# A change to a kernel

A Trainium2 kernel in raw Bass. Each change is traced through the code before it is run; then its result is given, and at the end why.

## The inputs

The reference program's inputs, by name, type and shape:

~~~text
L0_attn_x: float32 [8, 512, 128]
L0_attn_Wq: float32 [1024, 128]
L0_attn_Wk: float32 [1024, 128]
L0_attn_Wv: float32 [1024, 128]
L0_attn_Wo: float32 [128, 1024]
L0_attn_bo: float32 [128]
L0_attn_q_scale: float32 [16, 1, 64]
L0_attn_k_scale: float32 [16, 1, 64]
L0_ffn_proj_w: float32 [8, 128]
L0_ffn_proj_b: float32 [8]
L0_ffn_expert_bias: float32 [8]
L0_ffn_fc1_w: float32 [8, 256, 128]
L0_ffn_fc1_b: float32 [8, 256]
L0_ffn_fc2_w: float32 [8, 128, 256]
L0_ffn_fc2_b: float32 [8, 128]
L0_ffn_sh1_w: float32 [512, 128]
L0_ffn_sh1_b: float32 [512]
L0_ffn_sh2_w: float32 [128, 512]
L0_ffn_sh2_b: float32 [128]
L0_c: float32 [8, 128]
L0_wmod: float32 [128, 768]
~~~

## The kernel

This version passes the check below. Parts that the changes do not touch are left out, as marked.

~~~python
from contextlib import ExitStack
import concourse.bass as bass
from concourse import mybir
P = 128
ALU = mybir.AluOpType
ACT = mybir.ActivationFunctionType
AX = mybir.AxisListType
F32 = mybir.dt.float32
F32R = mybir.dt.float32r
I32 = mybir.dt.int32
U32 = mybir.dt.uint32
LN_EPS = 1e-5
# ... lines 13 to 20 left out
def after(engine, semaphore, value):
    if not (isinstance(value, int) and value <= 0):
        engine.wait_ge(semaphore, value)
def rsqrt_guess(nc, out, half, x, done):
    nc.vector.tensor_scalar(half, x, -0.5, None, ALU.mult)
    nc.vector.tensor_scalar(out.bitcast(I32), x.bitcast(I32), -0.5, RSQRT_MAGIC, ALU.mult, ALU.add).then_inc(done, 1)
def rsqrt_newton(nc, pool, out, half, tmp, c15, step, done):
    for k in range(3):
        if k:
            pool.wait_ge(step, done + 4 * k)
        nc.gpsimd.tensor_tensor(tmp, out, out, ALU.mult).then_inc(step, 1)
        pool.wait_ge(step, done + 4 * k + 1)
        nc.gpsimd.tensor_tensor(tmp, tmp, half, ALU.mult).then_inc(step, 1)
        pool.wait_ge(step, done + 4 * k + 2)
        nc.gpsimd.tensor_tensor(tmp, tmp, c15, ALU.add).then_inc(step, 1)
        pool.wait_ge(step, done + 4 * k + 3)
        nc.gpsimd.tensor_tensor(out, out, tmp, ALU.mult).then_inc(step, 1)
NEWTON_OPS = 12
def adaln_attention_moe(nc, x, Wq, Wk, Wv, Wo, bo, q_scale, k_scale, proj_w, proj_b, expert_bias,
                        fc1_w, fc1_b, fc2_w, fc2_b, sh1_w, sh1_b, sh2_w, sh2_b, c, wmod, out):
    B, N, C = x.shape
    H, DH = q_scale.shape[0], q_scale.shape[2]
    E, EH = fc1_b.shape
    SH = sh1_b.shape[0]
    NT = N // P
    HP = H // 2
# ... lines 47 to 53 left out
    with ExitStack() as whole:
        whole.enter_context(nc.allow_non_contiguous_dma(reason="a few small vectors go on partitions"))
        def alloc(scope):
            def sb(name, shape, dt=F32):
                return scope.enter_context(nc.sbuf_tensor(name, shape, dt))
            def pb(name, shape=(P, 512)):
                return scope.enter_context(nc.psum_tensor(name, list(shape), F32))
            def sem(name):
                return scope.enter_context(nc.semaphore(name))
            return sb, pb, sem
        sb, pb, sem = alloc(whole)
# ... lines 65 to 73 left out
        bank = [pb(f"bank{i}") for i in range(3)]
# ... lines 75 to 81 left out
        TILES = SH // P + E * (EH // P)
        SHT = SH // P
# ... lines 84 to 87 left out
        gate_rows = free[:, 0:E * N].rearrange("p (e n) -> p e n", e=E)
        y_sum, yT = free[:, E * N:(E + 1) * N], free[:, (E + 1) * N:(E + 2) * N]
# ... lines 90 to 95 left out
        def high_h2(q):
            cols = slice(q * N, (q + 1) * N)
            nc.scalar.activation(h2_h[:, cols], h2_all[:, cols], ACT.Copy).then_inc(s_h2h, 1)
        def low_h2(pool, q):
            pool.wait_ge(s_h2h, q + 1)
            cols = slice(q * N, (q + 1) * N)
            nc.gpsimd.tensor_tensor(h2_l[:, cols], h2_all[:, cols], h2_h[:, cols].bitcast(F32),
                                    ALU.subtract).then_inc(s_h2l, 1)
        with ExitStack() as scope:
# ... lines 105 to 139 left out
            def aggregate(dve, count):
# ... lines 141 to 144 left out
                nc.vector.tensor_scalar(var_eps[:], mean_var[:, :, 1], LN_EPS, None, ALU.add).then_inc(ve_done, 1)
                nc.vector.tensor_scalar(neg_mean[:], mean_var[:, :, 0], -1.0, None, ALU.mult).then_inc(nm_done, 1)
# ... lines 147 to 149 left out
            def inverse_std(pool, count):
# ... lines 151 to 154 left out
                nc.gpsimd.tensor_tensor(ln_shift[:], neg_mean[:], rstd[:], ALU.mult).then_inc(shift_done, 1)
# ... lines 156 to 162 left out
            with ExitStack() as scope0:
# ... lines 164 to 187 left out
                with nc.Block() as block:
                    @block.sync
                    def _(sp):
                        for n, w in enumerate((Wq, Wk, Wv)):
                            sp.dma_start(raw[:, n], w.rearrange("(r p) c -> p r c", p=P)).then_inc(s_w[n], 16)
                            if n == 0:
                                sp.dma_start(x1_all[:, 0:NT], x_tok[:, 0:NT]).then_inc(x0_in, 16)
                        sp.dma_start(raw_o[:], Wo).then_inc(s_w[3], 16)
                        sp.dma_start(bo_col[:], bo.rearrange("(c o) -> c o", o=1)).then_inc(s_small, 16)
                        sp.dma_start(sh2b_col[:], sh2_b.rearrange("(c o) -> c o", o=1)).then_inc(s_small, 16)
# ... lines 198 to 202 left out
                        sp.dma_start(projT[:], proj_w.rearrange("e c -> c e")).then_inc(s_small, 16)
                        sp.dma_start(projb_row[:], proj_b.partition_broadcast(P)).then_inc(s_small, 16)
                        sp.dma_start(ebias_row[:], expert_bias.partition_broadcast(P)).then_inc(s_small, 16)
                        sp.wait_ge(s_small, 9 * 16)
                        sp.dma_start(x1_all[:, NT:], x_tok[:, NT:]).then_inc(x_in, 16)
                    @block.gpsimd
                    def _(pool):
                        nc.gpsimd.memset(ident[:], 0.0).then_inc(s_ident, 1)
                        pool.wait_ge(s_ident, 1)
                        nc.gpsimd.affine_select(out=ident[:], in_=ident[:], compare_op=ALU.not_equal, fill=1.0,
                                                base=0, pattern=[[-1, P]], channel_multiplier=1).then_inc(s_ident, 1)
# ... lines 214 to 239 left out
                    def _(act):
# ... lines 241 to 244 left out
                        for j in range(8):
                            act.wait_ge(s_wt, j + 1)
                            nc.scalar.activation(weight_part((wqkv_h, wo_h), j // 2, j % 2), bank[j][:],
                                                 ACT.Copy).then_inc(s_wh, 1)
# ... lines 249 to 252 left out
                    def _(dve):
                        dve.wait_ge(s_exp, 1)
                        nc.vector.tensor_scalar(eT[:], eT[:], 1.0, None, ALU.add).then_inc(s_silu, 1)
# ... lines 256 to 258 left out
                        nc.vector.tensor_tensor(siluT[:], eT[:], cT[:], ALU.mult).then_inc(s_silu, 1)
# ... lines 260 to 273 left out
                        nc.vector.tensor_copy(mod_sb[:], bank[0][:, 0:6 * B]).then_inc(s_mc, 1)
# ... lines 275 to 279 left out
                        for k, v in enumerate((GA, GB)):
                            nc.vector.tensor_scalar(signT[:, k], mod_sb[:, v * B:(v + 1) * B], 0.0, 2.0,
                                                    ALU.is_ge, ALU.mult).then_inc(s_mc, 1)
                            nc.vector.scalar_tensor_tensor(out=clampT[:, k], in0=mod_sb[:, v * B:(v + 1) * B],
                                                           scalar=-1.0, in1=mod_sb[:, v * B:(v + 1) * B],
                                                           op0=ALU.mult, op1=ALU.max).then_inc(s_mc, 1)
# ... lines 286 to 288 left out
                        for k, v in enumerate((GA, GB)):
                            nc.vector.scalar_tensor_tensor(out=modT[:, v], in0=signT[:, k], scalar=-1.0,
                                                           in1=clampT[:, k], op0=ALU.add, op1=ALU.mult).then_inc(s_mc, 1)
# ... lines 292 to 295 left out
            hT_h = sb("hT_h", [P, N], F32R)
            hT_l = sb("hT_l", [P, N], F32R)
# ... lines 298 to 303 left out
            probs = sb("probs", [P, 4, N])
# ... lines 305 to 308 left out
            inv_row = sb("inv_row", [P, 2, N])
            oT = sb("oT", [P, N])
            oT_h = sb("oT_h", [P, HP, N], F32R)
            oT_l = sb("oT_l", [P, HP, N], F32R)
            h1_out = sb("h1_out", [P, N])
            m_out = sb("m_out", [P, N])
            mod1 = sb("mod1", [P, 2])
            mod2 = sb("mod2", [P, 4])
            S_BANK, O_BANK, PJ_BANK = bank[0:3], bank[5], bank[6]
            FRONT_BANKS = bank[0:7] + bank[0:1]
            XT_BANK = M_BANK = bank[7]
# ... lines 320 to 364 left out
            def over_batches(engine, batch):
                batch(0)
                with engine.Fori(1, LAST) as b:
                    batch(b)
                batch(LAST)
# ... lines 370 to 390 left out
            with nc.Block() as block:
                @block.sync
                def _(sp):
                    sp.wait_ge(av_step, NT * HP * B)
                    sp.dma_start(raw_up[:, 0:SHT], sh1_w.rearrange("(r p) c -> p r c", p=P)).then_inc(s_shared, 16)
                    sp.dma_start(raw_down[:, 0:SHT], sh2_w.rearrange("c (r h) -> c r h", h=P)).then_inc(s_shared, 16)
                    sp.dma_start(raw_up[:, SHT:], fc1_w.rearrange("e (r p) c -> p (e r) c", p=P)).then_inc(s_up, 16)
                    sp.dma_start(raw_down[:, SHT:].rearrange("p (e r) h -> p e (r h)", e=E),
                                 fc2_w.rearrange("e c h -> c e h")).then_inc(s_down, 16)
                @block.tensor
                def _(pe):
                    def project(w, hp, wb, t, front=None):
# ... lines 403 to 406 left out
                        cols = slice(hp % HP * P, (hp % HP + 1) * P)
                        toks = slice(t * P, (t + 1) * P)
                        nc.tensor.matmul(o, hT_h[:, toks], wqkv_h[:, :, cols], start=True, stop=False)
                        nc.tensor.matmul(o, hT_h[:, toks], wqkv_l[:, :, cols], start=False, stop=False)
                        nc.tensor.matmul(o, hT_l[:, toks], wqkv_h[:, :, cols], start=False,
# ... lines 412 to 424 left out
                    def scores(u, hp, pair):
# ... lines 426 to 429 left out
                        toks = slice(pair * P, (pair + 1) * P)
                        own = parts[:, hp % 2]
                        for q, k in ((QH, KH), (QH, KL), (QL, KH)):
                            for head in range(2):
                                rows = slice(head * DH, (head + 1) * DH)
                                last = nc.tensor.matmul(s_bank(hp, 2 * pair + head)[:], own[rows, q, toks], own[rows, k],
# ... lines 436 to 438 left out
                    def transpose_probs(u, pair):
# ... lines 440 to 443 left out
                        for head in range(2):
                            for j in range(NT):
                                for half in range(2):
                                    rows = slice(half * DH, (half + 1) * DH)
                                    at = (NT * head + j) * DH
                                    last = nc.tensor.transpose(T2[:, half, at:at + DH],
                                                               probs[rows, (2 * pair + head) % 4, j * P:(j + 1) * P],
                                                               ident[rows, rows])
# ... lines 452 to 460 left out
                    def weigh_values(u, hp, j):
# ... lines 462 to 465 left out
                        for head in range(2):
                            rows = slice(head * DH, (head + 1) * DH)
                            cols = slice(2 * P + head * DH, 2 * P + (head + 1) * DH)
                            last = nc.tensor.matmul(O_BANK[rows, :], qkv[:, hp % 4, j, cols],
# ... lines 470 to 495 left out
                    def router(b, *free):
# ... lines 497 to 499 left out
                        for t in range(NT):
                            last = nc.tensor.matmul(M_BANK[:, t * E:(t + 1) * E], m_out[:, t * P:(t + 1) * P], projT[:],
# ... lines 502 to 552 left out
                    def batch(b):
                        for hp in range(HP):
                            slot(b, hp)
# ... lines 556 to 561 left out
                    over_batches(pe, batch)
# ... lines 563 to 571 left out
                def _(act):
                    def copy_projection(w, hp, t, bank=PJ_BANK):
                        act.wait_ge(pj_ready, NT * w + t + 1)
                        after(act, av_step, NT * (w - 4) + t + 1)
                        nc.scalar.activation(qkv[:, hp % 4, t], bank[:, 0:3 * P], ACT.Copy).then_inc(pj_copied, 1)
# ... lines 577 to 579 left out
                    def high_q(w, hp):
                        act.wait_ge(qt_ready, w + 1)
                        after(act, s_ready, S_TILES * (w - 1))
                        nc.scalar.activation(parts[:, hp % 2, QH], XT_BANK[:], ACT.Copy,
                                             scale=qk_scale[:, hp % HP:hp % HP + 1]).then_inc(qh_done, 1)
                    def high_k(w, hp):
                        act.wait_ge(kt_ready, w + 1)
                        nc.scalar.activation(parts[:, hp % 2, KH], XT_BANK[:], ACT.Copy).then_inc(kh_done, 1)
# ... lines 588 to 594 left out
                    def copy_transposed(u, hp, pair):
                        act.wait_ge(t_ready, NT * u + pair + 1)
                        nc.scalar.activation(pair_tiles(hp, pair), t_pair, ACT.Copy).then_inc(t_act, 1)
                    def copy_inverse(u, hp):
                        act.wait_ge(r_ready, u + 1)
                        after(act, o_done, u - 1)
                        nc.scalar.activation(inv_row[:, hp % 2], XT_BANK[:], ACT.Copy).then_inc(r_copied, 1)
# ... lines 602 to 617 left out
                    def keep_h2(b):
                        act.wait_ge(h2_done, b + 1)
                        nc.scalar.activation(h2_all[:, bass.ts(b, N)], m_out[:], ACT.Copy).then_inc(h2_kept, 1)
# ... lines 621 to 650 left out
                    def batch(b):
                        for hp in range(HP):
                            slot(b, hp)
# ... lines 654 to 661 left out
                    over_batches(act, batch)
# ... lines 663 to 674 left out
                def _(dve):
# ... lines 676 to 685 left out
                    def low_q(w, hp):
                        dve.wait_ge(qh_done, w + 1)
                        nc.vector.scalar_tensor_tensor(out=parts[:, hp % 2, QL], in0=XT_BANK[:],
                                                       scalar=qk_scale[:, hp % HP:hp % HP + 1],
                                                       in1=parts[:, hp % 2, QH].bitcast(F32), op0=ALU.mult,
# ... lines 691 to 707 left out
                    def normalise(u, hp):
# ... lines 709 to 711 left out
                        nc.vector.tensor_tensor(oT[:], O_BANK[:], inv_row[:, hp % 2], ALU.mult).then_inc(o_done, 1)
                    def take_mod(dst, cols, b, done, free):
                        after(dve, *free)
                        for k, v in enumerate(cols):
                            last = nc.vector.tensor_copy(dst[:, k:k + 1], modT[:, v, bass.ts(b, 1)])
                        last.then_inc(done, 1)
                    def split_h1(b, t):
                        dve.wait_ge(h1_done, b + 1)
                        after(dve, pj_ready, NT * (HP * b - 1) + t + 1)
                        toks = slice(t * P, (t + 1) * P)
# ... lines 722 to 725 left out
                    def add_y(b, k):
# ... lines 727 to 731 left out
                        nc.vector.scalar_tensor_tensor(out=m_out[:], in0=M_BANK[:], scalar=mod2[:, 0:1], in1=m_out[:],
                                                       op0=ALU.mult, op1=ALU.add).then_inc(y_more, 1)
                    def residual(b):
                        dve.wait_ge(yT_ready, b + 1)
                        rows = x1_all[:, bass.ts(b, NT)]
                        nc.vector.tensor_tensor(rows, M_BANK[:].rearrange("p (t c) -> p t c", t=NT), rows,
                                                ALU.add).then_inc(x1_done, 1)
                    def logits(b):
                        dve.wait_ge(z_ready, b + 1)
                        rows = z_all[:, bass.ts(b, NT)]
                        nc.vector.tensor_tensor(rows, M_BANK[:, 0:NT * E].rearrange("p (t e) -> p t e", t=NT),
                                                projb_row[:].unsqueeze(1).to_broadcast([P, NT, E]), ALU.add).then_inc(z_done, 1)
# ... lines 744 to 754 left out
                    def norm_first(b, hp, pair):
                        rows = norm_of(b, hp)
                        if rows and pair == 1:
                            stats_there(dve, rows[1])
                        if not is_const(b, LAST) and (hp, pair) in ((5, 1), (5, 2), (5, 3), (6, 0)):
                            split_h1(b + 1, (pair - 1) % NT)
                    def norm_last(b, hp, pair):
                        rows = norm_of(b, hp)
                        if rows and pair == 0:
                            tile_stats(rows[0])
                            if hp == H1T_HP - 1:
                                take_mod(mod1, (CA, SA), b + 1, mod1_done, (h1_done, b + 1))
                        if rows and pair == 1:
                            aggregate(dve, rows[1])
                            guess_std(dve, rows[1])
# ... lines 770 to 798 left out
                    def batch(b):
                        for hp in range(HP):
                            slot(b, hp)
# ... lines 802 to 809 left out
                    over_batches(dve, batch)
# ... lines 811 to 823 left out
                def _(pool):
                    def square_projection(w, hp, t):
# ... lines 826 to 829 left out
                        nc.gpsimd.tensor_tensor(sq[:, t], qk, qk, ALU.mult).then_inc(sq_done, 1)
                    def normalise_qk(w, hp):
# ... lines 832 to 835 left out
                        for part in range(2):
                            rows = qkv[:, hp % 4, :, part * P:(part + 1) * P].rearrange("p t (n d) -> p t n d", d=DH)
                            by = scale[:, :, 2 * part:2 * part + 2].unsqueeze(3).to_broadcast([P, NT, 2, DH])
                            nc.gpsimd.tensor_tensor(rows, rows, by, ALU.mult).then_inc(qn_done, 1)
                    def widen(u, hp):
# ... lines 841 to 843 left out
                        nc.gpsimd.tensor_tensor(inv_wide[:], src.unsqueeze(3).to_broadcast([P, NT, 2, DH]),
                                                c1.unsqueeze(2).unsqueeze(3).to_broadcast([P, NT, 2, DH]),
                                                ALU.mult).then_inc(wide_done, 1)
                    def split_o(u, hp):
                        pool.wait_ge(o_done, u + 1)
                        nc.gpsimd.tensor_tensor(oT_h[:, hp % HP], oT[:], c1.to_broadcast([P, N]), ALU.mult).then_inc(oh_done, 1)
# ... lines 850 to 873 left out
                    def batch(b):
                        for hp in range(HP):
                            slot(b, hp)
# ... lines 877 to 879 left out
                    over_batches(pool, batch)
# ... lines 881 to 890 left out
        with ExitStack() as scope:
            sb, pb, sem = alloc(scope)
            ROUTE = TT * E
            SPAN = ROUTE // P
            assert ROUTE % P == 0 and P % E == 0
            up_h = sb("up_h", [P, TILES, P], F32R)
            up_l = sb("up_l", [P, TILES, P], F32R)
            down_h = sb("down_h", [P, TILES, P], F32R)
            down_l = sb("down_l", [P, TILES, P], F32R)
            up_bias = sb("up_bias", [P, TILES])
            SPANS = P // E
            PER_ROWS = 32 // E
            b2_span = sb("b2_span", [P, PER_ROWS, C])
            gatesT = sb("gatesT", [P, ROUTE])
            shared = h2_all
            act_out = sb("act_out", [P, 4, N])
            hid_h = sb("hid_h", [P, 4, N], F32R)
            hid_l = sb("hid_l", [P, 4, N], F32R)
# ... lines 909 to 911 left out
            scratch_rows = gate_scratch.rearrange("(t e) k -> e t k", e=E)
            with ExitStack() as scope2:
# ... lines 914 to 936 left out
                def rt_tile(name, shape=(P, TT, E), dt=F32):
# ... lines 938 to 951 left out
                rev = rt_tile("rev", (P, E))
                rev_i = rt_tile("rev_i", (P, E), I32)
                ones = rt_tile("ones", (P, ROUTE))
                apart = rt_tile("apart", (P, P), I32)
                span_of = rt_tile("span_of", (P, PER_ROWS), I32)
                own_span = rt_tile("own_span", (P, PER_ROWS))
# ... lines 958 to 974 left out
                ROUNDS = SHT - 1
                FREE_CHUNKS = 2
                assert SEARCHES % ROUNDS == 0 and SEARCHES // ROUNDS <= B - FREE_CHUNKS
                TOP = 2 * (SEARCHES - 1)
                assert TOP + 2 == BITS
                def by_place(tile):
                    return tile[:].rearrange("p h (t e) -> p t h e", e=E)
                def in_pairs(tile):
                    return tile[:].rearrange("p (t h) e -> p t h e", h=SPAN)
                def weight_group(j):
                    low, high, raw = (up_l, up_h, raw_up) if j % 2 == 0 else (down_l, down_h, raw_down)
                    k = 4 * (j // 2)
                    flat = [w[:, k:k + 4].rearrange("p r c -> p (r c)") for w in (low, high)]
                    return flat[0], flat[1], weight_full[:, j % 2], raw[:, k:k + 4]
                GROUPS, FIRST_GROUPS = 2 * TILES // 4, 2 * SHT // 4
                assert GROUPS - FIRST_GROUPS == B
                weight_full = sb("weight_full", [P, 2, N])
                def group_bank(j):
                    return bank[j] if j < FIRST_GROUPS else bank[3]
                LAG2 = 3
                TURN_BANK, FIN_BANK, STATE_BANK, COUNT_BANK = bank[4:8]
# ... lines 996 to 998 left out
                H2_BANK, Y2_BANK = bank[0:2], bank[2]
                def chunks(engine, chunk):
# ... lines 1001 to 1004 left out
                with nc.Block() as block:
                    @block.sync
                    def _(sp):
                        sp.dma_start(up_bias[:, 0:SHT], sh1_b.rearrange("(r p) -> p r", p=P)).then_inc(s_bias, 16)
                        sp.dma_start(up_bias[:, SHT:], fc1_b.rearrange("e (r p) -> p (e r)", p=P)).then_inc(s_bias, 16)
                        for t in range(SPANS):
                            sp.dma_start(b2_all[t * E:(t + 1) * E, :], fc2_b).then_inc(s_bias2, 16)
                        sp.wait_ge(s_bias, 32)
                        sp.wait_ge(s_bias2, 16 * SPANS)
                    @block.gpsimd
                    def _(pool):
                        nc.gpsimd.iota(rev_i[:], pattern=[[-1, E]], base=E, channel_multiplier=0).then_inc(consts, 1)
                        nc.gpsimd.memset(ones[:], 1.0).then_inc(consts, 1)
                        pool.wait_ge(consts, 2)
                        nc.gpsimd.affine_select(out=earlier[:], in_=ones[:, 0:P], compare_op=ALU.is_gt, fill=0.0,
                                                base=0, pattern=[[1, P]], channel_multiplier=-1).then_inc(consts, 1)
                        nc.gpsimd.iota(apart[:], pattern=[[1, P]], base=P, channel_multiplier=-1).then_inc(consts, 1)
                        nc.gpsimd.iota(span_of[:], pattern=[[-E, PER_ROWS]], base=P, channel_multiplier=1).then_inc(consts, 1)
# ... lines 1023 to 1026 left out
                        def chunk(c):
                            for k in range(SHT):
                                n = SHT * c + k
                                pool.wait_ge(hi2_done, n + 1)
                                nc.gpsimd.tensor_tensor(hid_l[:, k], act_out[:, k], hid_h[:, k].bitcast(F32),
# ... lines 1032 to 1039 left out
                        pool.wait_ge(s_bias2, 16 * SPANS)
                        for j in range(PER_ROWS):
                            last = nc.gpsimd.tensor_tensor(b2_span[:, j], b2_all[:], own_span[:, j:j + 1].to_broadcast([P, C]),
                                                           ALU.mult)
                        last.then_inc(b2_made, 1)
                    @block.tensor
                    def _(pe):
# ... lines 1047 to 1065 left out
                        def up(c, k):
                            after(pe, gelu2_done, SHT * c + k - 1)
                            if k == 0:
                                pe.wait_ge(s_h2l, c + 1)
                            cols = bass.ts(c, N)
                            nc.tensor.matmul(H2_BANK[k % 2][:], up_h[:, k], h2_h[:, cols], start=True, stop=False)
                            nc.tensor.matmul(H2_BANK[k % 2][:], up_l[:, k], h2_h[:, cols], start=False, stop=False)
                            nc.tensor.matmul(H2_BANK[k % 2][:], up_h[:, k], h2_l[:, cols], start=False,
                                             stop=True).then_inc(up2_ready, 1)
                        def down(c, k):
                            if k == 0:
                                after(pe, shared_kept, c)
                            pe.wait_ge(lo2_done, SHT * c + k + 1)
                            nc.tensor.matmul(Y2_BANK[:], down_h[:, k], hid_h[:, k], start=(k == 0), stop=False)
                            nc.tensor.matmul(Y2_BANK[:], down_l[:, k], hid_h[:, k], start=False, stop=False)
                            nc.tensor.matmul(Y2_BANK[:], down_h[:, k], hid_l[:, k], start=False,
                                             stop=(k == SHT - 1)).then_inc(down2_done, 1)
                        def chunk(c, first_count=None):
                            for k in range(SHT):
# ... lines 1085 to 1087 left out
                                if k >= LAG2:
                                    down(c, k - LAG2)
                                elif not first_chunk(c):
                                    down(c - 1, SHT + k - LAG2)
# ... lines 1092 to 1109 left out
                        for k in range(SHT - LAG2, SHT):
                            down(B - 1, k)
                    @block.scalar
                    def _(act):
                        nc.scalar.activation(t1[:], z_all[:], ACT.Exp, scale=-1.0).then_inc(s_sig, 1)
                        def high_group(j):
# ... lines 1116 to 1118 left out
                            nc.scalar.activation(full, group_bank(j)[:], ACT.Copy).then_inc(s_wh, 1)
                            nc.scalar.activation(hi, group_bank(j)[:], ACT.Copy).then_inc(s_wh, 1)
                        def keep(c):
                            act.wait_ge(down2_done, SHT * (c + 1))
                            nc.scalar.activation(shared[:, bass.ts(c, N)], Y2_BANK[:], ACT.Copy).then_inc(shared_kept, 1)
                        def chunk(c):
                            for k in range(SHT):
                                n = SHT * c + k
# ... lines 1127 to 1130 left out
                                nc.scalar.activation(act_out[:, k], H2_BANK[k % 2][:], ACT.Gelu,
# ... lines 1132 to 1134 left out
                                nc.scalar.activation(hid_h[:, k], act_out[:, k], ACT.Copy).then_inc(hi2_done, 1)
# ... lines 1136 to 1145 left out
                    def _(dve):
# ... lines 1147 to 1152 left out
                        def spread(row):
                            return row[:].unsqueeze(2).to_broadcast([P, TT, E])
# ... lines 1155 to 1162 left out
                        link(nc.vector.tensor_scalar(apart[:], apart[:], E - 1, None, ALU.bitwise_and))
                        link(nc.vector.tensor_scalar(same[:], apart[:], 0.0, None, ALU.is_equal))
                        link(nc.vector.tensor_tensor(earlier[:], earlier[:], same[:], ALU.mult))
                        link(nc.vector.tensor_scalar(span_of[:], span_of[:], E * (PER_ROWS - 1), None, ALU.bitwise_and))
                        nc.vector.tensor_scalar(own_span[:], span_of[:], float(E), None, ALU.is_lt).then_inc(spans_made, 1)
                        rev_all = rev[:].unsqueeze(1).to_broadcast([P, TT, E])
                        dve.wait_ge(s_sig, 1)
                        link(nc.vector.tensor_scalar(t1[:], t1[:], 1.0, None, ALU.add))
                        link(nc.vector.reciprocal(t1[:], t1[:]))
                        link(nc.vector.tensor_tensor(t1[:], t1[:], ebias_row[:].unsqueeze(1).to_broadcast([P, TT, E]), ALU.add))
# ... lines 1173 to 1175 left out
                        link(nc.vector.tensor_tensor(t1[:], t1[:], spread(m1), ALU.mult))
                        link(nc.vector.reduce_sum(m1[:], t1[:], AX.X))
                        link(nc.vector.reciprocal(m1[:], m1[:]))
                        link(nc.vector.tensor_tensor(prob[:], t1[:], spread(m1), ALU.mult))
                        def first_max(values, best, choice):
                            link(nc.vector.reduce_max(best[:], values[:], AX.X))
                            link(nc.vector.tensor_tensor(t2[:], values[:], spread(best), ALU.is_equal))
                            link(nc.vector.tensor_tensor(t2[:], t2[:], rev_all, ALU.mult))
# ... lines 1184 to 1186 left out
                        link(nc.vector.scalar_tensor_tensor(out=t1[:], in0=top1[:], scalar=-2.0, in1=prob[:],
                                                            op0=ALU.mult, op1=ALU.add))
                        first_max(t1, m2, top2)
                        link(nc.vector.tensor_tensor(den[:], m1[:], m2[:], ALU.add))
                        link(nc.vector.tensor_scalar(den[:], den[:], CLIP, None, ALU.max))
                        link(nc.vector.reciprocal(den[:], den[:]))
                        link(nc.vector.tensor_tensor(w1[:], m1[:], den[:], ALU.mult), wait=False)
                        link(nc.vector.tensor_tensor(w2[:], m2[:], den[:], ALU.mult))
                        link(nc.vector.tensor_tensor(t1[:], top1[:], spread(w1), ALU.mult), wait=False)
                        link(nc.vector.tensor_tensor(t2[:], top2[:], spread(w2), ALU.mult))
                        link(nc.vector.tensor_tensor(by_place(weight), in_pairs(t1), in_pairs(t2), ALU.add))
                        link(nc.vector.scalar_tensor_tensor(out=t1[:], in0=top1[:], scalar=-1.0, in1=top2[:],
                                                            op0=ALU.add, op1=ALU.add))
                        nc.vector.tensor_tensor(by_place(ranked), in_pairs(t1), by_place(weight), ALU.add).then_inc(routed, 1)
                        dve.wait_ge(turned, 2)
                        link(nc.vector.tensor_copy(rankedT[:], rankedT_ps))
                        def search(m):
                            for j in range(3):
                                last = nc.vector.tensor_scalar((passed, equal, run)[j][:], rankedT[:], cand_u[:, j:j + 1].bitcast(F32), None,
                                                               ALU.is_ge, ALU.add, accum_out=part_count[:, j:j + 1])
                            last.then_inc(count_in, 1)
                            dve.wait_ge(count_out, m + 1)
                            nc.vector.tensor_scalar(enough[:], COUNT_BANK[:, 0:3], float(CAP), None, ALU.is_ge, ALU.add,
                                                    accum_out=digits).then_inc(thr, 1)
                            dve.wait_ge(thr, 5 * m + 1)
                            nc.vector.tensor_scalar(inc_u[:], digits, float(2 ** (TOP - 2 * m)), None,
                                                    ALU.mult).then_inc(thr, 1)
                            dve.wait_ge(thr, 5 * m + 2)
                            if m < SEARCHES - 1:
                                nc.vector.tensor_tensor(cand_u[:], less_u, inc_u[:].to_broadcast([P, 3]), ALU.bitwise_or)
                            nc.vector.tensor_tensor(thr_u, thr_u, inc_u[:], ALU.bitwise_or).then_inc(thr, 1)
                            nc.vector.tensor_scalar(digit_u[:], digit_u[:], 2, None, ALU.logical_shift_right).then_inc(thr, 1)
                            dve.wait_ge(thr, 5 * m + 4)
                            nc.vector.tensor_tensor(less_u, thr_u.to_broadcast([P, 3]), digit_u[:], ALU.bitwise_or).then_inc(thr, 1)
                            dve.wait_ge(thr, 5 * m + 5)
                        for m in range(SEARCHES):
                            search(m)
                        limit = thr_u.bitcast(F32)
                        link(nc.vector.tensor_scalar(passed[:], rankedT[:], limit, None, ALU.is_gt, ALU.add,
                                                     accum_out=in_part[:, 0:1]), wait=False)
                        link(nc.vector.tensor_scalar(equal[:], rankedT[:], limit, None, ALU.is_equal, ALU.add,
                                                     accum_out=in_part[:, 1:2]))
                        nc.vector.tensor_tensor_scan(run[:], ones[:], equal[:], 0.0, ALU.mult, ALU.add).then_inc(fin_in, 1)
                        dve.wait_ge(fin_out, 1)
                        link(nc.vector.tensor_scalar(room[:], FIN_BANK[:, 0:1], -1.0, float(CAP), ALU.mult, ALU.add))
                        link(nc.vector.tensor_tensor(room[:], room[:], FIN_BANK[:, 3:4], ALU.subtract))
                        link(nc.vector.scalar_tensor_tensor(out=run[:], in0=run[:], scalar=room[:], in1=equal[:],
                                                            op0=ALU.is_le, op1=ALU.mult))
                        link(nc.vector.tensor_tensor(run[:], run[:], passed[:], ALU.add))
                        nc.vector.tensor_tensor(gatesT[:], run[:], probT_ps, ALU.mult).then_inc(gT2_copied, 1)
# ... lines 1237 to 1256 stand in the diff
            down_done = sem("down_done")
            mod3_done = sem("mod3_done")
            yc_done = sem("yc_done")
            z3_ready = sem("z3_ready")
            out_done = sem("out_done")
            stored = sem("stored")
            def over_all(engine, batch):
# ... lines 1264 to 1275 stand in the diff
                @block.sync
                def _(sp):
                    def store(b):
                        sp.wait_ge(out_done, b + 1)
# ... lines 1280 to 1286 stand in the diff
                        for e in range(E):
                            if e == E // 2 and store_too:
                                store(b - 2)
                            load_gates(b, e)
                    sp.wait_ge(gT2_copied, 1)
                    sp.dma_start(gate_scratch, gatesT[:]).then_inc(gT2_out, 16)
                    sp.wait_ge(gT2_out, 16)
                    load_gates(0, 0)
                    for e in range(1, E):
                        load_gates(0, e)
                    batch(1, False)
                    with sp.Fori(2, B) as b:
                        batch(b)
                    store(B - 2)
                    store(B - 1)
                    sp.wait_ge(stored, 16 * B)
                @block.tensor
                def _(pe):
                    def up(b, k):
                        after(pe, gelu_done, ET * b + k - 3)
                        cols = bass.ts(b, N)
                        o, w = H_BANK[k % 4][:], SHT + k
# ... lines 1309 to 1332 stand in the diff
                        pe.wait_ge(yc_done, b + 1)
                        after(pe, out_done, b)
# ... lines 1335 to 1369 stand in the diff
                                             bias=mod3[:, 1:2]).then_inc(yc_done, 1)
                    def batch(b):
# ... lines 1372 to 1378 stand in the diff
                                high(b, k - 1)
                            elif not none_before(b):
                                high(b - 1, ET - 1)
                            if k == 6 and not none_before(b):
                                take_sum(b - 1)
                    over_all(act, batch)
                    high(B - 1, ET - 1)
                    take_sum(B - 1)
                @block.vector
# ... lines 1388 to 1405 stand in the diff
                            last = nc.vector.tensor_copy(mod3[:, j:j + 1], modT[:, v, bass.ts(b, 1)])
                        last.then_inc(mod3_done, 1)
                    def add_residual(b):
                        dve.wait_ge(z3_ready, b + 1)
# ... lines 1410 to 1439 stand in the diff
                def _(pool):
# ... lines 1441 to 1447 stand in the diff
        "L0_attn_k_scale", "L0_ffn_proj_w", "L0_ffn_proj_b", "L0_ffn_expert_bias", "L0_ffn_fc1_w", "L0_ffn_fc1_b",
        "L0_ffn_fc2_w", "L0_ffn_fc2_b", "L0_ffn_sh1_w", "L0_ffn_sh1_b", "L0_ffn_sh2_w", "L0_ffn_sh2_b", "L0_c",
        "L0_wmod"]
def kernel(**inputs):
    import numpy as np
    import concourse.bacc as bacc
    from concourse.bass_utils import run_bass_kernel_spmd
    nc = bacc.Bacc("TRN2", target_bir_lowering=False, num_devices=1)
    arrays, args = {}, []
    for name in _INS:
        a = np.ascontiguousarray(inputs[name])
        arrays[f"in_{name}"] = a
        args.append(nc.dram_tensor(f"in_{name}", a.shape, mybir.dt.from_np(a.dtype), kind="ExternalInput").ap())
    shape = arrays["in_L0_attn_x"].shape
    args.append(nc.dram_tensor("out_0", shape, F32, kind="ExternalOutput").ap())
    adaln_attention_moe(nc, *args)
    r = run_bass_kernel_spmd(nc, [arrays], core_ids=[0])
    return r.results[0]["out_0"]
~~~

## The check

Each version is built for the chip and then run in the instruction-level simulator with its race detector on. The run must end, and the outputs must be finite and agree with the reference within bounds. A version can fail by a data race, a semaphore race, a deadlock, NaN or inf, wrong values, a read of memory that it has not written, or a refusal by the build. The simulator fills memory that was never written with NaN and refuses most reads of bytes that still belong to an earlier tile.

## Change 1, to the kernel above

~~~diff
--- before.py
+++ after.py
@@ -1237,20 +1237,22 @@
             sb, pb, sem = alloc(scope)
             ET = TILES - SHT
             LAG = 4
-            gated = sb("gated", [P, 4, N])
+            weighed = sb("weighed", [P, 2, N])
             mod3 = sb("mod3", [P, 2])
             H_BANK, Y_BANKS, Z_BANK = bank[0:4], [y[:] for y in bank[4:6]], bank[6]
-            BIAS_BANKS = [y[:] for y in bank[4:8]]
+            BIAS_BANKS = [y[:] for y in bank[6:8]]
             BIAS_SETS = B // len(BIAS_BANKS)
-            assert SPANS == 2 * B and len(BIAS_BANKS) * PER_ROWS == SPANS and BIAS_SETS * 2 == PER_ROWS == 4
+            assert SPANS == 2 * B and PER_ROWS == 4 and BIAS_SETS == LAG == 4
+            def bias_batch(part, g):
+                return 4 * (part % 2) + 2 * g + part // 2
             gT2_out = sem("gT2_out")
             bias_ready = sem("bias_ready")
             bias_added = sem("bias_added")
             rows_in = [sem(f"rows_in{e}") for e in range(E)]
-            ysum_done = sem("ysum_done")
+            sum_done = sem("sum_done")
             up_ready = sem("up_ready")
             gelu_done = sem("gelu_done")
-            gated_done = sem("gated_done")
+            mul_done = sem("mul_done")
             hi_done = sem("hi_done")
             lo_even = sem("lo_even")
             lo_odd = sem("lo_odd")
@@ -1264,12 +1266,6 @@
                 batch(0)
                 with engine.Fori(1, B) as b:
                     batch(b)
-            def over_pairs(engine, batch):
-                batch(0, 0)
-                batch(1, 1)
-                with engine.Fori(1, B // 2) as h:
-                    for parity in range(2):
-                        batch(2 * h + parity, parity)
             def none_before(b):
                 return isinstance(b, int) and b == 0
             with nc.Block() as block:
@@ -1280,7 +1276,7 @@
                         sp.dma_start(out_tok[bass.ds(b, 1)].rearrange("o p t c -> p (o t) c"),
                                      x1_all[:, bass.ts(b, NT)]).then_inc(stored, 16)
                     def load_gates(b, e):
-                        after(sp, gated_done, ET * (b - 1) + 2 * (e + 1))
+                        after(sp, mul_done, E * (b - 1) + e + 1)
                         sp.dma_start(gate_rows[:, e].rearrange("p (t k) -> p t k", t=NT // SPAN),
                                      scratch_rows[e, bass.ts(b, NT // SPAN)].partition_broadcast(P)).then_inc(rows_in[e], 16)
                     def batch(b, store_too=True):
@@ -1309,24 +1305,23 @@
                         nc.tensor.matmul(o, up_h[:, w], h2_h[:, cols], start=True, stop=False)
                         nc.tensor.matmul(o, up_l[:, w], h2_h[:, cols], start=False, stop=False)
                         nc.tensor.matmul(o, up_h[:, w], h2_l[:, cols], start=False, stop=True).then_inc(up_ready, 1)
-                    def down(b, parity, k):
-                        if k == 0:
-                            if none_before(b):
-                                pe.wait_ge(bias_added, B)
-                            after(pe, ysum_done, b - 1)
+                    def down(b, k):
+                        if k % 2 == 0:
+                            after(pe, mul_done, E * b + k // 2 - 1)
                         pe.wait_ge((lo_even, lo_odd)[k % 2], ET // 2 * b + k // 2 + 1)
-                        w, out = SHT + k, Y_BANKS[parity]
-                        nc.tensor.matmul(out, down_h[:, w], hid_h[:, k % 4], start=(k == 0), stop=False)
+                        w, out = SHT + k, Y_BANKS[k // 2 % 2]
+                        nc.tensor.matmul(out, down_h[:, w], hid_h[:, k % 4], start=(k % 2 == 0), stop=False)
                         nc.tensor.matmul(out, down_l[:, w], hid_h[:, k % 4], start=False, stop=False)
                         nc.tensor.matmul(out, down_h[:, w], hid_l[:, k % 4], start=False,
-                                         stop=(k == ET - 1)).then_inc(down_done, 1)
+                                         stop=(k % 2 == 1)).then_inc(down_done, 1)
                     def expert_biases(part):
                         after(pe, bias_added, len(BIAS_BANKS) * part)
                         for half in range(2):
                             for g in range(len(BIAS_BANKS)):
-                                rows = slice(32 * g, 32 * (g + 1))
+                                span = 2 * bias_batch(part, g) + half
+                                rows = slice(32 * (span // PER_ROWS), 32 * (span // PER_ROWS + 1))
                                 last = nc.tensor.matmul(BIAS_BANKS[g][:, half * ROUTE:(half + 1) * ROUTE],
-                                                        b2_span[rows, 2 * part + half], gatesT[rows, :],
+                                                        b2_span[rows, span % PER_ROWS], gatesT[rows, :],
                                                         start=True, stop=True)
                         last.then_inc(bias_ready, 1)
                     def back_to_tokens(b):
@@ -1335,35 +1330,32 @@
                         for t in range(NT):
                             last = nc.tensor.transpose(Z_BANK[:, t * P:(t + 1) * P], yT[:, t * P:(t + 1) * P], ident[:])
                         last.then_inc(z3_ready, 1)
-                    def batch(b, parity):
+                    def batch(b):
                         for k in range(ET):
-                            if k == LAG - 1 and not none_before(b):
-                                down(b - 1, 1 - parity, ET - 1)
+                            if none_before(b) and k < BIAS_SETS:
+                                expert_biases(k)
                             up(b, k)
                             if k >= LAG:
-                                down(b, parity, k - LAG)
-                            elif k < LAG - 1 and not none_before(b):
-                                down(b - 1, 1 - parity, ET + k - LAG)
-                            if none_before(b) and k == LAG - 1:
-                                expert_biases(1)
+                                down(b, k - LAG)
+                            elif not none_before(b):
+                                down(b - 1, ET + k - LAG)
                             if k == 8 and not none_before(b):
                                 back_to_tokens(b - 1)
                     pe.wait_ge(gT2_copied, 1)
                     pe.wait_ge(b2_made, 1)
-                    expert_biases(0)
-                    over_pairs(pe, batch)
+                    over_all(pe, batch)
                     for k in range(ET - LAG, ET):
-                        down(B - 1, (B - 1) % 2, k)
+                        down(B - 1, k)
                     back_to_tokens(B - 1)
                 @block.scalar
                 def _(act):
                     def high(b, k):
                         n = ET * b + k
-                        act.wait_ge(gated_done, n + 1)
+                        act.wait_ge(gelu_done, n + 1)
                         after(act, down_done, n - 3)
-                        nc.scalar.activation(hid_h[:, k % 4], gated[:, k % 4], ACT.Copy).then_inc(hi_done, 1)
+                        nc.scalar.activation(hid_h[:, k % 4], act_out[:, k % 4], ACT.Copy).then_inc(hi_done, 1)
                     def take_sum(b):
-                        act.wait_ge(ysum_done, b + 1)
+                        act.wait_ge(sum_done, E * (b + 1))
                         act.wait_ge(mod3_done, b + 1)
                         after(act, z3_ready, b)
                         nc.scalar.activation(yT[:], y_sum[:], ACT.Identity, scale=mod3[:, 0:1],
@@ -1372,7 +1364,7 @@
                         for k in range(ET):
                             n = ET * b + k
                             act.wait_ge(up_ready, n + 1)
-                            after(act, gated_done, n - 3)
+                            after(act, (lo_even, lo_odd)[k % 2], ET // 2 * b + k // 2 - 1)
                             nc.scalar.activation(act_out[:, k % 4], H_BANK[k % 4][:], ACT.Gelu,
                                                  bias=up_bias[:, SHT + k:SHT + k + 1]).then_inc(gelu_done, 1)
                             if k >= 1:
@@ -1388,18 +1380,27 @@
                 def _(dve):
                     def low(b, k):
                         dve.wait_ge(hi_done, ET * b + k + 1)
-                        nc.vector.tensor_tensor(hid_l[:, k % 4], gated[:, k % 4], hid_h[:, k % 4].bitcast(F32),
+                        nc.vector.tensor_tensor(hid_l[:, k % 4], act_out[:, k % 4], hid_h[:, k % 4].bitcast(F32),
                                                 ALU.subtract).then_inc(lo_odd, 1)
                     def add_biases(part):
                         dve.wait_ge(bias_ready, part + 1)
                         for g in range(len(BIAS_BANKS)):
-                            cols = slice((BIAS_SETS * g + part) * N, (BIAS_SETS * g + part + 1) * N)
+                            cols = slice(bias_batch(part, g) * N, (bias_batch(part, g) + 1) * N)
                             nc.vector.tensor_tensor(shared[:, cols], BIAS_BANKS[g], shared[:, cols],
                                                     ALU.add).then_inc(bias_added, 1)
-                    def add_shared(b, parity):
-                        dve.wait_ge(down_done, ET * (b + 1))
-                        after(dve, yc_done, b)
-                        nc.vector.tensor_tensor(y_sum[:], Y_BANKS[parity], shared[:, bass.ts(b, N)], ALU.add).then_inc(ysum_done, 1)
+                    def weigh(b, e):
+                        dve.wait_ge(rows_in[e], 16 * (b + 1))
+                        dve.wait_ge(down_done, ET * b + 2 * e + 2)
+                        after(dve, sum_done, E * b + e - 1)
+                        nc.vector.tensor_tensor(weighed[:, e % 2], Y_BANKS[e % 2], gate_rows[:, e],
+                                                ALU.mult).then_inc(mul_done, 1)
+                    def add_up(b, e):
+                        if e == 0:
+                            after(dve, yc_done, b)
+                        dve.wait_ge(mul_done, E * b + e + 1)
+                        after(dve, sum_done, E * b + e)
+                        base = y_sum if e else shared[:, bass.ts(b, N)]
+                        nc.vector.tensor_tensor(y_sum, weighed[:, e % 2], base, ALU.add).then_inc(sum_done, 1)
                     def take_mod3(b):
                         after(dve, yc_done, b)
                         for j, v in enumerate((GB, GB_B2)):
@@ -1410,30 +1411,26 @@
                         rows = x1_all[:, bass.ts(b, NT)]
                         nc.vector.tensor_tensor(rows, Z_BANK[:].rearrange("p (t c) -> p t c", t=NT), rows,
                                                 ALU.add).then_inc(out_done, 1)
-                    def batch(b, parity):
+                    def batch(b):
                         for k in range(ET):
-                            n = ET * b + k
-                            if k % 2 == 0:
-                                dve.wait_ge(rows_in[k // 2], 16 * (b + 1))
-                            if k == LAG - 1 and not none_before(b):
-                                add_shared(b - 1, 1 - parity)
-                            dve.wait_ge(gelu_done, n + 1)
-                            after(dve, (lo_even, lo_odd)[k % 2], ET // 2 * b + k // 2 - 1)
-                            nc.vector.tensor_tensor(gated[:, k % 4], gate_rows[:, k // 2], act_out[:, k % 4],
-                                                    ALU.mult).then_inc(gated_done, 1)
-                            if k % 2 == 0 and k > 0:
-                                low(b, k - 1)
-                            elif k == 0 and not none_before(b):
-                                low(b - 1, ET - 1)
+                            owner_of = (b, (k - LAG) // 2) if k >= LAG else (b - 1, (ET + k - LAG) // 2)
+                            due = k % 2 == 1 and (k >= LAG or not none_before(b))
+                            if none_before(b) and k % 2 == 1 and k < 2 * BIAS_SETS:
+                                add_biases(k // 2)
+                            if due:
+                                weigh(*owner_of)
+                            if k % 2 == 1:
+                                low(b, k)
+                            if due:
+                                add_up(*owner_of)
                             if k == LAG and not none_before(b):
                                 take_mod3(b - 1)
                             if k == 10 and not none_before(b):
                                 add_residual(b - 1)
-                    for part in range(BIAS_SETS):
-                        add_biases(part)
-                    over_pairs(dve, batch)
-                    low(B - 1, ET - 1)
-                    add_shared(B - 1, (B - 1) % 2)
+                    over_all(dve, batch)
+                    for e in range(E - LAG // 2, E):
+                        weigh(B - 1, e)
+                        add_up(B - 1, e)
                     take_mod3(B - 1)
                     add_residual(B - 1)
                 @block.gpsimd
@@ -1441,7 +1438,7 @@
                     def batch(b):
                         for k in range(0, ET, 2):
                             pool.wait_ge(hi_done, ET * b + k + 1)
-                            nc.gpsimd.tensor_tensor(hid_l[:, k % 4], gated[:, k % 4], hid_h[:, k % 4].bitcast(F32),
+                            nc.gpsimd.tensor_tensor(hid_l[:, k % 4], act_out[:, k % 4], hid_h[:, k % 4].bitcast(F32),
                                                     ALU.subtract).then_inc(lo_even, 1)
                     over_all(pool, batch)
 _INS = ["L0_attn_x", "L0_attn_Wq", "L0_attn_Wk", "L0_attn_Wv", "L0_attn_Wo", "L0_attn_bo", "L0_attn_q_scale",
~~~

### Trace

**Step 1. Hunks in order.**
- Setup: `gated` [P,4,N] goes, `weighed` [P,2,N] comes. `BIAS_BANKS` shrinks from `bank[4:8]` to `bank[6:8]`, `bias_batch` is new, and the assert is rewritten.
- Semaphores: `ysum_done` becomes `sum_done`, and `gated_done` becomes `mul_done`.
- `over_pairs` goes; every engine uses `over_all`.
- SP: `load_gates` waits on `mul_done`.
- PE: `down` makes one accumulation group per expert (two tiles), alternating `bank[4]` and `bank[5]`. The `bias_added` wait in `down` goes. `expert_biases` indexes by span and is issued inside batch 0 at k = 0..3, ahead of `up`.
- ACT: `high` reads `act_out`; gelu waits on `lo_even`/`lo_odd`; `take_sum` waits on `sum_done`.
- DVE: `low` reads `act_out`; `weigh` and `add_up` are new; `add_biases` moves inside batch 0 at odd k; `add_shared` goes.
- Pool: `low` reads `act_out`.

**Step 2. Constants.** The old assert gives `B // 4 * 2 == 4` and `SPANS == 2 * B` with `SPANS` = 16, so B = 8, E = 8 and PER_ROWS = 4. `GROUPS - FIRST_GROUPS == B` gives ET = 16. Now `BIAS_SETS` = 8 // 2 = 4 = LAG, so the new assert holds. SBUF use falls by two N-wide slices.

**Step 3. Does the bias mapping cover every batch once?** `4 * (part % 2) + 2 * g + part // 2` gives parts 0..3 the batches {0,2}, {4,6}, {1,3}, {5,7}. For batch 6, spans 12 and 13 give rows 96..127 and `b2_span` indices 0 and 1. The old code reached batch 6 with g = 3, part = 0, which is rows 96 and indices 0 and 1. The two agree. Both halves of one bank in one part use the same 32 rows, and parts are separated by `bias_added`, so different row tiles do not meet in a bank.

**Step 4. Weighing after the down product.** A gate is one number per token, so multiplying the down output by `gate_rows[:, e]` equals gating the hidden values. The bias is added separately, already gated. `weigh` has one PSUM input, within the Trainium skill's PSUM page limit for VectorE. Each expert starts its bank at even k and stops at odd k. Expert e reuses the bank of e-2 and waits for `mul_done` ≥ E*b + e - 1, which is exactly weigh(b, e-2).

**Step 5. Slot reuse.** Gelu of tile n overwrites tile n-4. Its wait, `ET // 2 * b + k // 2 - 1`, counts the low of tile n-4 on the matching parity; at k = 4, b = 0 it is 1, the low of tile 0. That low had waited on `hi_done`, so both readers are finished. `high` waits for `down_done` ≥ n-3, tile n-4, which frees `hid_h` and, through `hi_done`, `hid_l`. `weighed[e % 2]` waits for `sum_done` ≥ E*b + e - 1, which is add_up(b, e-2).

**Step 6. Was the removed `pe.wait_ge(bias_added, B)` still needed?** It guarded Y banks shared with the biases, and those banks are now disjoint. Its other effect was ordering `shared` before its reader. add_up(0,0) at k = 5 waits for `mul_done` ≥ 1 from weigh(0,0), which stands behind add_biases(0) on DVE's FIFO queue. Batch 1's columns are added at k = 5 of batch 0, before their use. `Z_BANK` = `bank[6]` is first transposed into after `yc_done` ≥ 1, which follows eight sums issued behind add_biases(3). No fault appears there.

**Step 7. Can the new issue places in batch 0 all be reached?** PE runs, per k:
- `if none_before(b) and k < BIAS_SETS: expert_biases(k)`, then `up(b, k)`.

`expert_biases(part)` begins with `after(pe, bias_added, len(BIAS_BANKS) * part)`, so parts 0..3 wait for none, 2, 4, 6.

DVE at odd k runs `add_biases(k // 2)`, then `low(b, k)`. Part 0 is therefore at k = 1 and part 1 at k = 3, with low(0,1) between them. Each part adds 2 to `bias_added`.

By hand:
- PE k = 0: biases(0) makes `bias_ready` 1; up(0,0) makes `up_ready` 1.
- DVE k = 1: add_biases(0) makes `bias_added` 2.
- PE k = 1: biases(1) passes on 2, `bias_ready` 2; up(0,1) makes `up_ready` 2.
- ACT k = 0 and 1: gelu 0, gelu 1, high(0,0). Now `gelu_done` = 2 and `hi_done` = 1.
- ACT k = 2: gelu 2 comes first and waits for `up_ready` ≥ 3. high(0,1) stands behind it, since high(b, k - 1) follows the gelu of k.
- DVE: low(0,1) waits for `hi_done` ≥ 2, which only high(0,1) gives. add_biases(1) stands behind it.
- PE k = 2: biases(2) waits for `bias_added` ≥ 4. up(0,2), the only source of `up_ready` = 3, stands behind it.

**Step 8. Is there any way out of that ring?** The only increments of `bias_added` are in `add_biases`, two each, so 4 needs add_biases(1). The only increments of `hi_done` are in `high`. Pool's low(0,0) passes on `hi_done` 1 and raises only `lo_even`; its next instruction waits for 3. SP cannot raise `bias_added`, `hi_done` or `up_ready`. Queues do not pass a blocked wait. The ring is PE (`bias_added` 4) → DVE (`hi_done` 2) → ACT (`up_ready` 3) → PE. It closes on every schedule. In the old code the biases were added before DVE's first batch, so no `low` stood between parts.

**Step 9. Remaining waits in steady state, briefly.** add_up(b,0) at DVE k = 5 waits for `yc_done` ≥ b, given by take_sum(b-1) after ACT's high(b,5). That needs up(b,6), which PE can reach, and `mod3_done` from DVE k = 4, so it would close. `load_gates(b, e)` waits for weigh(b-1, e), the last reader of that row. Only batch 0's start-up is broken.

**Step 10. Forecast.** Operands, shapes and arithmetic look sound. The start-up ring of step 7 is certain and is met before any output is stored. The forecast is a deadlock in the last block, at PE's third bias set with `bias_added` stuck at 2.

Verdict before the run: it deadlocks (chance of passing: 3 in 100).

### Result

The version deadlocked.

~~~text
DeadlockException: Deadlock detected!
simulate(): machine quiescent with 59 timeline(s) still parked — deadlock:
  core 0 I-10218: parked on SemWait { wait: SyncWait { sync_type: semaphore, id: 210, ant_name: Some("mul_done"), wait_mode: sem_ge_imm, wait_value: Some(1), wait_reg: None }, receive_overhead_ns: 0 }
  core 0 I-10351: parked on SemWait { wait: SyncWait { sync_type: semaphore, id: 198, ant_name: Some("bias_added"), wait_mode: sem_ge_imm, wait_value: Some(4), wait_reg: None }, receive_overhead_ns: 29 }
  core 0 I-10720: parked on SemWait { wait: SyncWait { sync_type: semaphore, id: 208, ant_name: Some("up_ready"), wait_mode: sem_ge_imm, wait_value: Some(3), wait_reg: None }, receive_overhead_ns: 8 }
[cut]
~~~

## Trying a fix

Steps 7 and 8 found this ring. The cut message shows `bias_added` awaited at 4, `up_ready` at 3 and `mul_done` at 1; `hi_done` is not in the printed part. The repair must put set p behind `up(0, 2p-2)`, so PE takes one set per two tiles, as DVE does.

~~~diff
--- before.py
+++ after.py
@@ -1333,6 +1333,6 @@
                     def batch(b):
                         for k in range(ET):
-                            if none_before(b) and k < BIAS_SETS:
-                                expert_biases(k)
+                            if none_before(b) and k % 2 == 0 and k < 2 * BIAS_SETS:
+                                expert_biases(k // 2)
                             up(b, k)
                             if k >= LAG:
~~~

Sets 1, 2 and 3 now stand behind `up(0,1)`, `up(0,3)` and `up(0,5)`. Their waits for `bias_added` 2, 4 and 6 need at most tiles 0, 2 and 4, so each closes. DVE's fourth set needs `bias_ready` 4, given before `up(0,6)`; `weigh(0,0)` needs only tile 1's down product. Bank reuse keeps its waits. The remaining risk is a race or wrong value that the deadlock hid; a recount of the steady-state waits shows none. Chance of passing: 88 in 100.

The patched version passed the check.

The run confirms that the patched batch 0 and the steady state end without race or wrong value in the simulator (the patched version was not run on a chip). The patch cures the ring and gives up only early issue of bias sets 1 to 3. "must put set p" is too strong: DVE's `add_biases` places could move instead. "needs only tile 1's down product" is false: `down_done` ≥ 2 counts tiles 0 and 1.

## Why change 1 failed

The deciding rule comes from the code: in-order streams with monotone semaphore waits that form a closed cycle cannot go on. Before the change, DVE ran every `add_biases` ahead of its first batch, so no `low` stood in front of one. A chip would hang too (not run); the Trainium skill's page on debugging hangs lists an unsatisfiable set of semaphore waits as a cause.

The trace in hindsight. Step 7 decided it, by playing PE, ACT and DVE through k = 0 to 3; step 8 closed the ring. The run of the change bears both out.

Step 6 is false in "eight sums issued behind add_biases(3)". `add_biases(3)` falls at k = 7 and `add_up(0, 0)` at k = 5, so seven sums of batch 0 are behind it. The order before the first `Z_BANK` transpose still holds, since `yc_done` needs all eight. Step 1 is false in "every engine uses `over_all`": SP keeps its own loop, `batch(1, False)` and then `sp.Fori(2, B)`. Nothing later rests on that.

The patched version passed with the new bias mapping, the two alternating Y banks, the slot waits and the steady state of step 9 in it, so the simulator accepts them together; none was run alone. Steps 7 and 8 rested on no left-out lines.

To carry over. When one-off start-up work is moved into the first trips of a pipelined loop on several engines, play each queue in issue order and check that no start-up wait needs an engine already blocked on a later trip's product. Here the consumer's slower pace, one part per two trips against the producer's one per trip, closed the ring.
